# A change to a kernel

A Trainium2 kernel in raw Bass. Each change is traced through the code before it is run; then its result is given, and at the end why.

## The inputs

From the reference program:

~~~python
kernel_name = 'mk_perceiver_d1_seqx_r4_20a85d'
~~~

The reference program's inputs, by name, type and shape:

~~~text
x: float32 [8, 64, 256]
ctx_768: float32 [8, 1601, 192]
mask_BxS2_bk0: bool [8, 1601]
L0_xattn_ln_x_g: float32 [192]
L0_xattn_ln_x_b: float32 [192]
L0_xattn_ln_l_g: float32 [256]
L0_xattn_ln_l_b: float32 [256]
L0_xattn_qn_g: float32 [64]
L0_xattn_kn_g: float32 [64]
L0_xattn_Wq: float32 [256, 256]
L0_xattn_Wkv: float32 [512, 192]
L0_xattn_Wlkv: float32 [512, 256]
L0_xattn_Wo: float32 [256, 256]
L0_xattn_bo: float32 [256]
L0_attn_mu0: float32 [256]
L0_attn_W_x0: float32 [160, 256]
L0_attn_W_x2: float32 [256, 160]
L0_attn_x_bias: float32 [5, 256]
L0_attn_W_r: float32 [128, 256]
L0_attn_W_w1: float32 [64, 256]
L0_attn_W_w2: float32 [128, 64]
L0_attn_b_w2: float32 [128]
L0_attn_W_k: float32 [128, 256]
L0_attn_W_v: float32 [256, 256]
L0_attn_W_g: float32 [256, 256]
L0_attn_bonus: float32 [4, 32]
L0_attn_gn_weight: float32 [256]
L0_attn_gn_bias: float32 [256]
L0_attn_W_o: float32 [256, 256]
L0_ffn_gate_w: float32 [16, 256]
L0_ffn_e_bias: float32 [16]
L0_ffn_gate_proj: float32 [16, 128, 256]
L0_ffn_up_proj: float32 [16, 128, 256]
L0_ffn_down_proj: float32 [16, 256, 128]
L0_ffn_shared_gate_w: float32 [128, 256]
L0_ffn_shared_up_w: float32 [128, 256]
L0_ffn_shared_down_w: float32 [256, 128]
~~~

## The kernel

This version passes the check below. Parts that the changes do not touch are left out, as marked.

~~~python
from contextlib import ExitStack
import numpy as np
import concourse.bass as bass
from concourse import mybir
F32 = mybir.dt.float32
F32R = mybir.dt.float32r
BF16 = mybir.dt.bfloat16
U8 = mybir.dt.uint8
I32 = mybir.dt.int32
ALU = mybir.AluOpType
ACT = mybir.ActivationFunctionType
AX = mybir.AxisListType
P = 128
B, T, D = 8, 64, 256
S, DC = 1601, 192
H, DH = 4, 64
NT = B * T // P
# ... lines 18 to 22 left out
ROW = DC + 1
# ... lines 24 to 27 left out
NG = (FULL + 1) // 2 + 1
NPAIR = H // 2
NE, INTER, TOPK, TOPG, NGRP = 16, 128, 4, 2, 4
# ... lines 31 to 55 left out
def build(nc, a, out):
    x_dram = a["x"].rearrange("b t d -> (b t) d").rearrange("(i p) d -> p i d", p=P)
    out_dram = out.rearrange("b t d -> (b t) d").rearrange("(i p) d -> p i d", p=P)
    with ExitStack() as ctx:
        def sb(name, shape, dt=F32):
            return ctx.enter_context(nc.sbuf_tensor(name, shape, dt))
        def sem(name):
            return ctx.enter_context(nc.semaphore(name))
        bank = ctx.enter_context(nc.psum_tensor("bank", [P, 8, 512], F32))
        ps = [bank[:, i, :] for i in range(8)]
# ... lines 66 to 80 left out
        ident = sb("ident", [P, P])
# ... lines 82 to 95 left out
        ones = sb("ones", [P, P])
# ... lines 97 to 106 left out
        qkg = sb("qkg", [P, 1])
        wo = sb("wo", [P, 2, D])
        bo = sb("bo", [1, D])
        wx0 = sb("wx0", [P, 2, 160])
# ... lines 111 to 128 left out
        xT = sb("xT", [P, 2, B * T])
# ... lines 130 to 141 left out
        vlat, qb, part_max, at = carve(at, (P, NT, D), (P, B * NPAIR, P), (P, 2, D))
        wkv_raw, wq, wlkv, qk, _ = carve(at_temp, (P, 2, 2 * D), (P, 2, D), (P, 2, 2 * D), (P, 2, NT, D))
        klT = big[:].rearrange("p i d -> p (i d)").rearrange("p (a k) -> p a k", a=NPAIR)
        wkT = sb("wkT", [P, NPAIR, 194])
# ... lines 146 to 156 left out
        qmax = sb("qmax", [P, NPAIR])
        lsum = sb("lsum", [P, NPAIR])
        rl = sb("rl", [P, NPAIR])
        side = sb("side", [P, 1922])
        ysb, olat, yT, diag, mbc, row_max_part, _ = carve(0, (P, NPAIR, ROW), (P, NPAIR, P), (P, 2, NPAIR, P), (P, NPAIR, P), (P, D), (P, D), of=side)
        wt, xpb, fe, _ = carve(0, (65, B * T), (32, B * T), (P, 12, NT, NE), of=side)
        experts, at = carve(0, (P, NE + 1, 3 * 2 * INTER))
        ed = experts[:, :, 4 * INTER:]
        delta, at = carve(at, (P, 2, B * T))
        at_mixed = at
        *mixed, at_tmix = carve(at, *[(P, 2, B * T)] * 5)
        aT, _ = carve(at_mixed, (P, NT, H, P))
        sil0, sil1, inter0, inter1, at_pw = carve(at_mixed, *[(P, B * T)] * 4)
        sil, inter = [sil0, sil1], [inter0, inter1]
        *tmix, at = carve(at_tmix, *[(P, B * T)] * 2)
        on, _ = carve(at_tmix - 2 * 2 * B * T, (P, NT, D))
        rblk1, _ = carve(at_tmix, (P, H, NT, P // 2))
        xpa, rT, rkT, ew, vn, sgT, ex, ruk, rblk0, at = carve(
            at, (P, B * T), (P, B * T), (P, B * T), (P, NT, 128), (P, NT, D), (P, 2, B * T), (P, LEVELS, B * T), (P, B * T), (P, H, NT, P // 2))
# ... lines 176 to 184 left out
        x_in = sem("x_in"); lat_in = sem("lat_in"); setup_in = sem("setup_in"); mixer_in = sem("mixer_in"); expert_in = sem("expert_in")
        ctx_in = [[sem(f"ctx_in{i}_{k}") for k in range(2)] for i in range(4)]; ctxT_in = [sem(f"ctxT_in{i}") for i in range(2)]; sd_in = [sem(f"sd_in{i}") for i in range(2)]
        mask_in_sem = sem("mask_in_sem"); stored = sem("stored")
        pool_const = sem("pool_const"); ones_ready = sem("ones_ready"); mask_ready = sem("mask_ready")
        ln_stats = sem("ln_stats"); ln_aggr = sem("ln_aggr"); ln_rstd = sem("ln_rstd"); ln_out = sem("ln_out")
        tok_T = sem("tok_T"); tok_T_evac = sem("tok_T_evac")
        wkv_scaled = sem("wkv_scaled"); wkv_sums = sem("wkv_sums"); wkv_ready = sem("wkv_ready"); keyq_const = sem("keyq_const"); qkg_ready = sem("qkg_ready"); wk_split = sem("wk_split")
# ... lines 192 to 198 stand in the diff
        sdT_mm = sem("sdT_mm"); sdT_evac = sem("sdT_evac")
        sd_rest = sem("sd_rest"); xs_split = sem("xs_split"); xs_rest = sem("xs_rest"); xs_early = sem("xs_early"); xs_small = sem("xs_small"); xs_side = sem("xs_side"); side_in = [sem(f"side_in{i}") for i in range(3)]
        k_mm = sem("k_mm"); k_sq = sem("k_sq"); k_ss = sem("k_ss"); k_r = sem("k_r"); s_norm = sem("s_norm"); s_max = sem("s_max")
        ls_mm = sem("ls_mm"); ls_evac = sem("ls_evac")
        max_ready = sem("max_ready"); maxT_mm = sem("maxT_mm"); max_diag = sem("max_diag"); mbc_mm = sem("mbc_mm"); mbc_evac = sem("mbc_evac")
        shifted = sem("shifted"); exp_done = sem("exp_done")
        y_part = sem("y_part"); y_mm = sem("y_mm"); y_evac = sem("y_evac"); olat_mm = sem("olat_mm"); olat_evac = sem("olat_evac")
        yT_mm = sem("yT_mm"); yT_evac = sem("yT_evac"); o_mm = sem("o_mm"); o_evac = sem("o_evac")
        res_mm = sem("res_mm"); res_add = sem("res_add")
        d_ready = sem("d_ready"); xx_ready = sem("xx_ready"); xp_mm = sem("xp_mm"); xp_act = sem("xp_act")
        wx2_zero = sem("wx2_zero"); wx2_in = sem("wx2_in"); mu_mm = sem("mu_mm"); mu_use = sem("mu_use"); mixed_even = sem("mixed_even"); mixed_odd = sem("mixed_odd")
        r_mm = sem("r_mm"); r_evac = sem("r_evac"); kk_mm = sem("kk_mm"); kk_evac = sem("kk_evac")
        w1_mm = sem("w1_mm"); w1_act = sem("w1_act"); w2_mm = sem("w2_mm"); w2_act = sem("w2_act")
        v_mm = sem("v_mm"); v_evac = sem("v_evac"); g_mm = sem("g_mm"); g_act = sem("g_act")
        e_mm = sem("e_mm"); e_act = sem("e_act"); ruk_ready = sem("ruk_ready"); dc_mm = sem("dc_mm")
        wv_centred = sem("wv_centred"); r_block = sem("r_block"); dc_evac = sem("dc_evac"); vd_ready = sem("vd_ready"); a_zero = sem("a_zero"); left_ready = sem("left_ready"); right_ready = sem("right_ready"); a_mm = sem("a_mm"); a_pick = sem("a_pick")
        av_mm = sem("av_mm"); o_sq = sem("o_sq")
        gn_var = sem("gn_var"); gn_r = sem("gn_r"); o_gated = sem("o_gated"); oT2_mm = sem("oT2_mm"); oT2_evac = sem("oT2_evac"); oT2_ready = sem("oT2_ready")
        gu_high = sem("gu_high"); gu_low = sem("gu_low"); ed_high = sem("ed_high"); ed_low = sem("ed_low")
        x_high = sem("x_high"); x_low = sem("x_low"); inter_high = sem("inter_high"); inter_low = sem("inter_low")
        gate_mm = sem("gate_mm"); gate_exp = sem("gate_exp"); comb_ready = sem("comb_ready")
        gu_mm = sem("gu_mm"); silu = sem("silu"); inter_ready = sem("inter_ready"); down_mm = sem("down_mm"); acc_done = sem("acc_done")
        pool_tick = sem("pool_tick"); vec_tick = sem("vec_tick")
# ... lines 222 to 234 left out
        groups = B * NG
        LEAD = NG + 5
        SHIFT = NG + 2
        SUM = NG + 4
        steps = groups + 2 * NG
        def lat_rows(b):
            return slice(T * (b % 2), T * (b % 2) + T)
# ... lines 242 to 249 left out
        ORDER = [1, 0, 2, 3, 4]
# ... lines 251 to 256 left out
        def _(sp):
# ... lines 258 to 319 left out
            for u in range(groups):
# ... lines 321 to 323 left out
                if g == 0 and b + 2 < B:
                    if b + 2 >= 4:
                        sp.wait_ge(y_part, NG * (b - 2) + 3)
                    else:
                        sp.wait_ge(fold_mm, 4)
                        sp.wait_ge(lat_nT, 4)
# ... lines 330 to 339 left out
                if 2 * NG <= u < 2 * NG + len(mixer_weights):
                    dst, src = mixer_weights[u - 2 * NG]
                    sp.dma_start(dst, src).then_inc(mixer_in, 16)
# ... lines 343 to 346 left out
            wait_lows(sp, groups - 1)
            sp.wait_ge(xs_side, groups)
            sp.wait_ge(y_mm, B - 2)
            sp.wait_ge(k_ss, groups)
# ... lines 351 to 358 left out
        MIXER = 18 * 16
        EXPERT = 3 * 16
        @block.gpsimd
        def _(pool):
# ... lines 363 to 368 left out
            pool.memset(ones[:], 1.0).then_inc(ones_ready, 1)
# ... lines 370 to 375 left out
            pool.memset(qb[:], 0.0).then_inc(pool_const, 1)
# ... lines 377 to 382 left out
            def context_scales(b):
# ... lines 384 to 389 left out
                pool.tensor_tensor(csd[:], cve[:, k], crs[:, k], ALU.mult).then_inc(ctx_ready, 2)
            def mask_bias():
                pool.wait_ge(mask_in_sem, 16)
                pool.tensor_scalar(mask_flat[:], mask_in[:], 1.0, -MASKED, ALU.subtract, ALU.mult).then_inc(mask_ready, 1)
# ... lines 394 to 416 left out
            def rstd_twice():
                pool.wait_ge(ln_aggr, 1)
                v, w = twice[:, 0], twice[:, 1]
                then(pool.tensor_scalar(v, mv[:, :, 1], LN_EPS, None, ALU.add))
                then(pool.tensor_tensor(v, v, neg_half[:, 0:NT], ALU.pow))
                then(pool.tensor_tensor(w, v, v, ALU.mult))
                then(pool.tensor_tensor(w, w, mv[:, :, 1], ALU.mult))
                then(pool.tensor_scalar(w, w, LN_EPS, None, ALU.add))
                then(pool.tensor_tensor(w, w, neg_half[:, 0:NT], ALU.pow))
                pool.tensor_tensor(rs[:], v, w, ALU.mult).then_inc(ln_rstd, 1)
# ... lines 427 to 435 left out
            for u in range(groups):
                b, g = divmod(u, NG)
                if u + 2 < groups:
# ... lines 439 to 444 left out
                if u == 0:
                    pool.wait_ge(fold_mm, 4)
                    pool.wait_ge(vlat_mm, 2)
                    pool.wait_ge(lat_nT, 4)
                    for i in (2, 3):
                        last = pool.memset(xh[i][:, :, DC:DC + 1], 1.0)
                    last.then_inc(wx2_zero, 1)
                if u == 6 * NG + 1:
                    rstd(1)
            rstd(2)
# ... lines 455 to 461 stand in the diff
                if k == 3:
                    pool.wait_ge(r_mm, 1)
                    pool.wait_ge(w1_mm, 1)
                    pool.memset(aT.rearrange("p i h t -> p (i h t)"), 0.0).then_inc(a_zero, 1)
            pool.wait_ge(dc_evac, 1)
            pool.wait_ge(v_evac, 2)
            pool.wait_ge(tok_T, 3)
            pool.tensor_tensor(vd.rearrange("p i (h d) -> p (i h) d", h=H), vn.rearrange("p i (h d) -> p (i h) d", h=H),
                               dcoef[:].rearrange("p i h -> p (i h)").unsqueeze(2).broadcast_to([P, NT * H, DH]), ALU.mult).then_inc(vd_ready, 1)
# ... lines 471 to 476 left out
            for h in range(2):
                pool.wait_ge(gn_var, h + 1)
                part = slice(2 * H * h, 2 * H * (h + 1))
                then(pool.tensor_scalar(hs[:, 2, part], hs[:, 1, part], 1.0 / DH, LN_EPS, ALU.mult, ALU.add))
# ... lines 481 to 492 left out
        def _(pe):
            def mm(out_, l, r, start=True, stop=True, shared=False):
                return nc.tensor.matmul(out_, l, r, start=start, stop=stop, skip_group_check=shared)
            def keep_warm(to, n):
                for _ in range(n):
                    mm(to[:, 0:2 * P], ident[:], wo[:, 0, :])
            LATENT_BANK = (2, 3, 6, 7)
            def weight_sums():
                pe.wait_ge(pool_const, 1)
                pe.wait_ge(wkv_scaled, 1)
                for c in range(2):
                    mm(ps[4][:], ones[0:CH[c], :], wkv[0:CH[c], c, :], c == 0, c == 1)
# ... lines 505 to 507 left out
            def turn_latents():
                pe.wait_ge(ln_out, NT)
                for i in range(NT):
                    for c in range(2):
                        last = nc.tensor.transpose(ps[c][:, i * P:(i + 1) * P], big[:, i, c * P:(c + 1) * P], ident[:])
                last.then_inc(tok_T, 1)
            def latent_queries(i):
                pe.wait_ge(tok_T_evac, 2)
                pe.wait_ge(lat_in, LATENT)
                to = ps[LATENT_BANK[i]]
                for c in range(2):
                    mm(to[:, 0:D], xT[:, c, i * P:(i + 1) * P], wq[:, c, :], c == 0, c == 1)
                for c in range(2):
                    last = mm(to[:, D:2 * D], xT[:, c, i * P:(i + 1) * P], wlkv[:, c, 0:D], c == 0, c == 1)
                last.then_inc(lat_mm, 1)
            def latent_values(k):
                for i in (2 * k, 2 * k + 1):
                    for c in range(2):
# ... lines 526 to 537 stand in the diff
                    for c in range(2):
                        last = nc.tensor.transpose(ps[4][:, pair * 194 + c * P:pair * 194 + c * P + TWIN[c]],
                                                   wkv[0:TWIN[c], c, pair * P:(pair + 1) * P], ident[0:TWIN[c], 0:TWIN[c]])
                last.then_inc(wkT_mm, 1)
            def turn_sd(b):
                pe.wait_ge(ctx_ready, 2 * (b + 1))
                if b == 1:
                    pe.wait_ge(ls_evac, 1)
                elif b:
                    pe.wait_ge(mbc_evac, b - 1)
                to = misc if b else ps[5]
                nc.tensor.transpose(to[0:FULL + 1, 0:P], csd[:], ident[:]).then_inc(sdT_mm, 1)
            def fold_queries():
                pe.wait_ge(wkT_evac, 1)
# ... lines 552 to 557 stand in the diff
                if b == 4:
                    pe.wait_ge(sdT_evac, 3)
                else:
                    pe.wait_ge(o_evac, 2 * (b - 4))
                for c in range(2):
                    for pair in range(NPAIR):
                        last = mm(misc[0:TWIN[c], (2 * c + pair) * P:(2 * c + pair + 1) * P], wkT[:, pair, c * P:c * P + TWIN[c]], qb[:, b * NPAIR + pair, :])
                last.then_inc(refold_mm, 1)
            def keys(n):
# ... lines 567 to 585 left out
                for i, t in enumerate(tiles(g)):
                    for s, (x_, w_) in enumerate(((0, 0), (0, 1), (2, 2), (3, 3), (1, 0))):
# ... lines 588 to 590 left out
            def latent_scores(b):
                if b == 0:
                    pe.wait_ge(lat_kT_evac, 1)
                for pair in range(NPAIR):
                    last = mm(spare_bank(b)[lat_rows(b), pair * P:(pair + 1) * P], klT[:, pair, b * T:(b + 1) * T], qb[:, b * NPAIR + pair, :])
                last.then_inc(ls_mm, 1)
            def turn_max(b):
# ... lines 598 to 606 left out
                for pair in range(NPAIR):
                    last = nc.tensor.transpose(misc[:, pair * P:(pair + 1) * P], row_max_part[:, pair * P:(pair + 1) * P], ident[:])
                last.then_inc(maxT_mm, 1)
            def spread_max(b):
                pe.wait_ge(max_diag, b + 1)
                mm(misc[:, 0:D], ones[:], diag[:].rearrange("p j k -> p (j k)")).then_inc(mbc_mm, 1)
            def context_sum(m):
# ... lines 614 to 617 left out
                for t in tiles(g):
                    r = rows(t)
                    for pair in range(NPAIR):
                        last = mm(y_bank[:, pair * D:pair * D + ROW], sn[b % 2][0:r, t, pair * P:(pair + 1) * P], xh[b % 4][0:r, t, :],
                           t == 0 and pair == 0, False, shared=True)
                last.then_inc(y_part, 1)
                if g == NG - 1:
                    for pair in range(NPAIR):
                        last = mm(y_bank[:, pair * D + ROW:pair * D + ROW + 1], lat_tile(b)[:, pair * P:(pair + 1) * P], ones[lat_rows(b), 0:1],
                                  False, pair == NPAIR - 1, shared=True)
                    last.then_inc(y_mm, 1)
            def latent_out(b):
# ... lines 630 to 635 left out
                for pair in range(NPAIR):
                    last = mm(misc[:, pair * P:(pair + 1) * P], lat_tile(b)[:, pair * P:(pair + 1) * P], vlat[lat_rows(b), b // 2, pair * P:(pair + 1) * P])
                last.then_inc(olat_mm, 1)
            def turn_sum(b):
# ... lines 640 to 643 left out
                for c in range(2):
                    for pair in range(NPAIR):
                        last = nc.tensor.transpose(misc[0:HEIGHT[c], (2 * c + pair) * P:(2 * c + pair + 1) * P], ysb[:, pair, c * P:c * P + HEIGHT[c]], ident[:])
                last.then_inc(yT_mm, 1)
            def head_out(b):
                pe.wait_ge(yT_evac, 2 * (b + 1))
                for pair in range(NPAIR):
                    to = misc[:, pair * P:(pair + 1) * P]
                    v = slice(D + pair * P, D + (pair + 1) * P)
                    mm(to, wkv[:, 0, v], yT[:, 0, pair, :], True, False)
                    mm(to, wkv[0:HEIGHT[1], 1, v], yT[0:HEIGHT[1], 1, pair, :], False, False)
                    last = mm(to, olat[:, pair, :], ident[:], False, True)
                last.then_inc(o_mm, 1)
            def project(i, to):
                pe.wait_ge(o_evac, 4 * (i + 1) if i else 8)
                if i == 0:
                    pe.wait_ge(mixer_in, MIXER)
                for c in range(NPAIR):
                    mm(to, oT[:, c, i * P:(i + 1) * P], wo[:, c, :], c == 0, False)
                last = mm(to, ones_row, bo[:], False, True)
                if i % 2:
                    last.then_inc(res_mm, 1)
            def turn_tokens(k, to):
                pe.wait_ge(ln_out, normed(1 + k))
                for i in (2 * (k % 2), 2 * (k % 2) + 1):
# ... lines 669 to 682 stand in the diff
            weight_sums()
            turn_latents()
            for i in range(NT):
                latent_queries(i)
            turn_key_weights()
            latent_values(0)
            latent_values(1)
            turn_sd(0)
            turn_queries()
            fold_queries()
            for u in range(steps):
                b, g = divmod(u, NG)
                if u < groups:
                    keys(u)
                if g == 0 and b < B:
                    latent_scores(b)
                if g == 0 and 2 <= b <= 5:
                    refold_queries(b + 2)
                if g == 0 and b == 6:
                    project(0, misc[:, 0:D])
# ... lines 703 to 716 stand in the diff
                    spread_max(b - 1)
                if g == 3 and 2 <= b <= B + 1:
                    latent_out(b - 2)
                if g == 4 and b == 7:
# ... lines 721 to 731 stand in the diff
                for c in range(2):
                    s = 2 * k + c
                    if s >= 4:
                        pe.wait_ge(mu_use, s - 3)
                    if i < 4:
# ... lines 737 to 739 left out
            def wait_mixed(k):
                pe.wait_ge(mixed_even, k + 1)
                pe.wait_ge(mixed_odd, k + 1)
# ... lines 743 to 746 left out
            for c in range(2):
                last = mm(ps[5][0:64, :], ww1[:, c, :], mixed[1][:, c, :], c == 0, c == 1)
# ... lines 749 to 751 left out
            for c in range(2):
                last = mm(ps[4][:], wr[:, c, :], mixed[0][:, c, :], c == 0, c == 1)
# ... lines 754 to 760 left out
            for c in range(2):
                last = mm(ps[6][:], wk[:, c, :], mixed[2][:, c, :], c == 0, c == 1)
# ... lines 763 to 774 left out
            pe.wait_ge(mu_use, 10)
# ... lines 776 to 779 left out
            def values(k):
                wait_mixed(3)
                pe.wait_ge(wv_centred, 1)
                for i in (2 * k, 2 * k + 1):
                    for c in range(2):
                        last = mm(ps[k][:, (i % 2) * D:(i % 2 + 1) * D], mixed[3][:, c, i * P:(i + 1) * P], wv[:, c, :], c == 0, c == 1)
# ... lines 786 to 823 left out
            def turn_gated(half):
                pe.wait_ge(o_gated, half + 1)
                for i in (2 * half, 2 * half + 1):
                    for c in range(2):
                        last = nc.tensor.transpose(ps[6 + half][:, c * 2 * P + (i % 2) * P:c * 2 * P + (i % 2 + 1) * P], on[:, i, c * P:(c + 1) * P], ident[:])
# ... lines 829 to 847 left out
            keep_warm(ps[0], 5)
# ... lines 849 to 852 left out
            keep_warm(ps[0], 5)
            pe.wait_ge(v_evac, 2)
            turn_tokens(2, ps[4])
            def router(half):
                pe.wait_ge(tok_T_evac, 5 + half)
                for i in (2 * half, 2 * half + 1):
                    for c in range(2):
                        last = mm(ps[6][:, i * NE:(i + 1) * NE], xT[:, c, i * P:(i + 1) * P], gatew[:, c, :], c == 0, c == 1)
# ... lines 861 to 863 left out
            keep_warm(ps[7], 2)
            PASSES = ((0, 0), (1, 0), (0, 1))
            def gate_up(e, half):
# ... lines 867 to 870 left out
                part = slice(half * 2 * P, (half + 1) * 2 * P)
                for j in range(2):
                    for s, (x_, w_) in enumerate(PASSES):
                        for c in range(2):
                            last = mm(ps[2 * e + j][:, part], gu_part[e][w_][:, j, c * INTER:(c + 1) * INTER], x_part[x_][:, c, part], s == 0 and c == 0, s == 2 and c == 1)
                    if half:
                        last.then_inc(gu_mm, 1)
            gate_up(0, 0)
            turn_tokens(3, ps[5])
            gate_up(1, 0)
# ... lines 881 to 886 stand in the diff
                for i in range(NT):
                    if e >= 2 and i % 2 == 0:
                        pe.wait_ge(acc_done, (e - 2) * NT + i + 2)
                    for s, (x_, w_) in enumerate(PASSES):
                        last = mm(ps[4 + 2 * (e % 2) + i // 2][:, (i % 2) * D:(i % 2 + 1) * D], inter_part[x_][:, i * P:(i + 1) * P], down_part[e % 2][w_], s == 0, s == 2)
# ... lines 892 to 894 left out
            for e in range(2, NE + 1):
                pe.wait_ge(inter_ready, e - 1)
                pe.wait_ge(gu_low, e + 1)
                for j in range(2):
                    for s, (x_, w_) in enumerate(PASSES):
# ... lines 900 to 905 left out
        def _(act):
            A = nc.scalar.activation
            def evac_latents():
                act.wait_ge(setup_in, SETUP)
                act.wait_ge(tok_T, 1)
                for c in range(2):
                    A(xT[:, c, :], ps[c][:], ACT.Identity, bias=lnl_b[:, c:c + 1], scale=lnl_g[:, c:c + 1]).then_inc(tok_T_evac, 1)
            def square_latents(i):
                act.wait_ge(lat_mm, i + 1)
                A(kn_sq(i), ps[(2, 3, 6, 7)[i]][:], ACT.Square).then_inc(lat_sq, 1)
            def evac_values(k):
                act.wait_ge(vlat_mm, k + 1)
# ... lines 918 to 929 stand in the diff
                act.wait_ge(fold_mm, j + 1)
                A(keyq[0:TWIN[c], 2 * c, 1:5, pair * P:(pair + 1) * P], ps[FOLD_BANK[j]][0:TWIN[c], :].rearrange("p (b q) -> p b q", b=4), ACT.Copy).then_inc(fold_high, 1)
            def refold_high_part(b):
                act.wait_ge(refold_mm, b - 3)
                for c in range(2):
                    last = A(keyq[0:TWIN[c], 2 * c, b % 4 + 1, :], misc[0:TWIN[c], 2 * c * P:2 * (c + 1) * P], ACT.Copy)
                last.then_inc(refold_high, 1)
            def twin(lo, hi):
                for j in range(2):
                    last = A(keyq[96:P, 2 + j, lo:hi, :], keyq[32 * j:32 * j + 32, 2, lo:hi, :].bitcast(F32), ACT.Copy)
                last.then_inc(key_twin, 1)
            def evac_sd(b):
# ... lines 942 to 944 left out
                A(sd_part[:, 0, :], (misc if b else ps[5])[0:FULL + 1, 0:P], ACT.Copy)
                A(sdT[:], (misc if b else ps[5])[0:FULL + 1, 0:P], ACT.Copy).then_inc(sdT_evac, 1)
            def split_high(n):
# ... lines 948 to 955 left out
                A(xs[n % 3][:, 0, 0:k], ctxT[b % 2][:, 0, 256 * g:256 * g + k], ACT.Copy).then_inc(xs_split, 1)
            def split_small(n):
# ... lines 958 to 961 left out
                A(xs[n % 3][0:96, 2:4, 0:k], ctxT[b % 2][0:96, 1:2, 256 * g:256 * g + k].broadcast_to([96, 2, k]), ACT.Copy).then_inc(xs_small, 1)
            def scale_context(n):
# ... lines 964 to 968 left out
                for t in tiles(g):
                    A(xh[b % 4][0:rows(t), t, 0:DC], xh[b % 4][0:rows(t), t, 0:DC], ACT.Copy, scale=crs[0:rows(t), b % 2, t:t + 1])
# ... lines 971 to 985 left out
            def evac_max(b):
# ... lines 987 to 989 left out
                A(mbc[:], misc[:, 0:D], ACT.Copy).then_inc(mbc_evac, 1)
            def evac_latent_scores(b):
# ... lines 992 to 995 left out
                A(lat_tile(b), spare_bank(b)[lat_rows(b), 0:D], ACT.Copy, scale=DH ** -0.5).then_inc(ls_evac, 1)
            def evac_turned_sum(b):
                act.wait_ge(yT_mm, b + 1)
                for c in range(2):
                    A(yT[0:HEIGHT[c], c, :, :], misc[0:HEIGHT[c], 2 * c * P:2 * (c + 1) * P].rearrange("p (j q) -> p j q", j=NPAIR), ACT.Copy).then_inc(yT_evac, 1)
            def evac_heads(b):
                act.wait_ge(o_mm, b + 1)
                for h in range(2):
                    part = slice(h * DH, (h + 1) * DH)
                    A(oT[part, :, b * T:(b + 1) * T], misc[part, 0:2 * P].rearrange("p (j k) -> p j k", j=NPAIR)[:, :, h * T:(h + 1) * T], ACT.Copy).then_inc(o_evac, 1)
            def evac_tokens(k, bank):
                act.wait_ge(tok_T, 2 + k)
                A(xT[:, :, (k % 2) * 2 * P:(k % 2 + 1) * 2 * P], bank[:].rearrange("p (c k) -> p c k", c=2), ACT.Copy).then_inc(tok_T_evac, 1)
            def first_tanh(half):
                part = slice(half * 2 * P, (half + 1) * 2 * P)
                act.wait_ge(xp_mm, half + 1)
# ... lines 1012 to 1019 left out
            A(wkT[:], ps[4][:, 0:388].rearrange("p (j k) -> p j k", j=NPAIR), ACT.Copy).then_inc(wkT_evac, 1)
# ... lines 1021 to 1064 left out
            act.wait_ge(mixer_in, MIXER)
# ... lines 1066 to 1071 left out
            A(rT[:], ps[4][:], ACT.Copy).then_inc(r_evac, 1)
# ... lines 1073 to 1078 left out
            A(rkT[:], ps[6][:], ACT.Copy).then_inc(kk_evac, 1)
            for s in range(2 * NT):
# ... lines 1081 to 1084 left out
                A(ex[:, first:last_lv, i * P:(i + 1) * P], ps[4 + s % 4][:, 0:n * P].rearrange("p (l n) -> p l n", l=n), ACT.Exp, scale=-1.0).then_inc(e_act, 1)
            for j in range(2):
                act.wait_ge(v_mm, j + 1)
                A(vn[:, 2 * j:2 * j + 2, :], ps[j][:], ACT.Copy).then_inc(v_evac, 1)
                if j == 0:
                    act.wait_ge(dc_mm, 1)
                    A(dcoef[:].rearrange("p i h -> p (i h)"), ps[3][:, 0:NT * H], ACT.Copy).then_inc(dc_evac, 1)
# ... lines 1092 to 1094 left out
            def gate_up_high(e):
                if e >= 2:
                    act.wait_ge(gu_mm, 2 * (e - 1))
                A(gu_part[e % 2][0].rearrange("p a b -> p (a b)"), experts[:, e, 0:512], ACT.Copy).then_inc(gu_high, 1)
            def down_high(e):
                if e >= 2:
                    act.wait_ge(down_mm, 2 * (e - 1))
                A(down_part[e % 2][0], ed[:, e, :], ACT.Copy).then_inc(ed_high, 1)
# ... lines 1103 to 1110 left out
            for half in range(2):
                act.wait_ge(oT2_mm, half + 1)
                for c in range(2):
                    A(oT2[:, c, half * 2 * P:(half + 1) * 2 * P], ps[6 + half][:, c * 2 * P:(c + 1) * 2 * P], ACT.Identity,
                      bias=gnb[:, c:c + 1], scale=gnw[:, c:c + 1]).then_inc(oT2_evac, 1)
            for half in range(2):
                evac_tokens(2 + half, ps[4 + half])
                part = slice(half * 2 * P, (half + 1) * 2 * P)
                A(x_part[0][:, :, part], ps[4 + half][:].rearrange("p (c k) -> p c k", c=2), ACT.Copy).then_inc(x_high, 1)
            act.wait_ge(gate_mm, 2)
            A(fe[:, 0], ps[6][:, 0:NT * NE], ACT.Exp, scale=-1.0).then_inc(gate_exp, 1)
            for e in range(NE + 1):
# ... lines 1123 to 1131 left out
                A(inter_part[0], inter[e % 2][:], ACT.Copy).then_inc(inter_high, 1)
# ... lines 1133 to 1135 left out
        def _(dve):
# ... lines 1137 to 1150 left out
            def norm_apply(n, src, dst):
                dve.wait_ge(ln_rstd, n + 1)
                for i in range(*NORMS[n]):
                    V.tensor_scalar(dst[:, i, :], src[:, i, :], mv[:, i, 0:1], rs[:, i:i + 1], ALU.subtract, ALU.mult).then_inc(ln_out, 1)
# ... lines 1155 to 1157 left out
            def group_stats(n):
# ... lines 1159 to 1165 left out
                for i, t in enumerate(tiles(g)):
# ... lines 1167 to 1169 left out
                for i, t in enumerate(tiles(g)):
                    last = V.bn_aggr(cmv[0:rows(t), b % 2, t, :], cst[0:rows(t), n % 2, i, :])
                if g in (2, NG - 1):
                    last.then_inc(caggr, 1)
            def latent_sums(i):
                dve.wait_ge(lat_sq, i + 1)
                sq = kn_sq(i).rearrange("p (j h d) -> p j h d", j=2, h=H)
                for j in range(2):
# ... lines 1178 to 1189 stand in the diff
                    last = V.tensor_copy(klT[:, pair, :], ps[6 + pair][:])
                last.then_inc(lat_kT_evac, 1)
            def fold_low_part(j):
                pair, c = divmod(j, 2)
                dve.wait_ge(fold_high, j + 1)
                part = slice(pair * P, (pair + 1) * P)
# ... lines 1196 to 1209 left out
            def key_sums(n):
# ... lines 1211 to 1215 left out
                then(V.tensor_reduce(kss[0:r, n % 2, 0:k].rearrange("p t h -> p (t h)"), ksq[n % 2][0:r, 0:k, :].rearrange("p t (h d) -> p (t h) d", h=H), AX.X, ALU.add))
                if g == 0:
                    dve.wait_ge(ctx_ready, 2 * (b + 1))
                V.scalar_tensor_tensor(kg_[0:r, n % 2, 0:k], cve[0:r, b % 2, 2 * g:2 * g + k].unsqueeze(2).broadcast_to([r, k, H]), DH * 1e-16,
                                       kss[0:r, n % 2, 0:k], ALU.mult, ALU.max).then_inc(k_ss, 1)
            def norm_scores(n):
# ... lines 1222 to 1226 left out
                V.tensor_tensor(sn[b % 2][0:r, 2 * g:2 * g + k, :].rearrange("p t (h q) -> p t h q", h=H),
                                bank[0:r, key_banks(n):key_banks(n) + k, D:2 * D].rearrange("p t (h q) -> p t h q", h=H),
                                kr[0:r, n % 2, 0:k].unsqueeze(3).broadcast_to([r, k, H, T]), ALU.mult).then_inc(s_norm, 1)
# ... lines 1230 to 1249 left out
            def max_diagonal(b):
                dve.wait_ge(maxT_mm, b + 1)
                then(V.tensor_reduce(qmax[:], misc[:, 0:D].rearrange("p (j k) -> p j k", j=NPAIR), AX.X, ALU.max))
                V.tensor_tensor(diag[:], ident[:].unsqueeze(1).broadcast_to([P, NPAIR, P]), qmax[:].unsqueeze(2).broadcast_to([P, NPAIR, P]), ALU.mult).then_inc(max_diag, 1)
# ... lines 1254 to 1263 left out
            def evac_sum(b):
# ... lines 1265 to 1270 left out
                V.tensor_tensor(ysb[:], y[:, :, 0:ROW], rl[:].unsqueeze(2).broadcast_to([P, NPAIR, ROW]), ALU.mult).then_inc(y_evac, 1)
            def evac_latent_out(b):
# ... lines 1273 to 1275 left out
                V.tensor_tensor(olat[:], misc[:, 0:2 * P].rearrange("p (j d) -> p j d", j=NPAIR), rl[:].unsqueeze(2).broadcast_to([P, NPAIR, P]), ALU.mult).then_inc(olat_evac, 1)
            def residual_stats(half, from_):
                tl = slice(2 * half, 2 * half + 2)
                dve.wait_ge(res_mm, half + 1)
                V.tensor_tensor(X[:, tl, :], X[:, tl, :], from_.rearrange("p (i d) -> p i d", i=2), ALU.add).then_inc(res_add, 1)
                dve.wait_ge(res_add, half + 1)
                norm_stats(1 + half, X)
            def differences(half):
                dve.wait_ge(tok_T_evac, 3 + half)
                part = slice(half * 2 * P, (half + 1) * 2 * P)
                for c in range(2):
                    xv = xT[:, c, part].rearrange("p (b t) -> p b t", t=T)
                    dv = delta[:, c, part].rearrange("p (b t) -> p b t", t=T)
                    V.tensor_tensor(dv[:, :, 1:T], xv[:, :, 0:T - 1], xv[:, :, 1:T], ALU.subtract)
                    V.tensor_scalar(dv[:, :, 0:1], xv[:, :, 0:1], -1.0, None, ALU.mult).then_inc(d_ready, 1)
                for c in range(2):
                    dve.wait_ge(d_ready, 2 * half + c + 1)
                    V.scalar_tensor_tensor(mixed[0][:, c, part], delta[:, c, part], mu0[:, c:c + 1], xT[:, c, part], ALU.mult, ALU.add).then_inc(xx_ready, 1)
# ... lines 1294 to 1301 left out
            for c in range(2):
                last = V.tensor_scalar(wkv[0:CH[c], c, :], wkv_raw[0:CH[c], c, :], lnx_g[0:CH[c], c:c + 1], None, ALU.mult)
            last.then_inc(wkv_scaled, 1)
            V.tensor_tensor(qkg[:], qg[:], kg[:], ALU.mult).then_inc(qkg_ready, 1)
# ... lines 1306 to 1309 left out
            for c in range(2):
                last = V.scalar_tensor_tensor(wkv[0:CH[c], c, :], ps[4][0:CH[c], :], -1.0 / DC, wkv[0:CH[c], c, :], ALU.mult, ALU.add)
# ... lines 1312 to 1320 left out
                last = V.tensor_copy(keyq[96:P, 2 + j, 0, :], keyq[32 * j:32 * j + 32, 2, 0, :].bitcast(F32))
            last.then_inc(wk_split, 1)
            for n in range(1, NG):
                group_stats(n)
            for i in range(NT):
# ... lines 1326 to 1331 stand in the diff
            for n in range(NG, LEAD):
                group_stats(n)
            for u in range(steps):
                b, g = divmod(u, NG)
                if u == 6 * NG + 1:
# ... lines 1337 to 1340 left out
                if g not in (2, 3) and 0 <= u - SHIFT < groups:
                    shift_scores(u - SHIFT)
                if g == 4 and 2 <= b <= B + 1:
                    evac_latent_out(b - 2)
                if u < groups:
# ... lines 1346 to 1353 left out
                    max_diagonal(b - 1)
                if g in (2, 3) and 0 <= u - SHIFT < groups:
                    shift_scores(u - SHIFT)
                if 0 <= u - 1 < groups:
                    norm_scores(u - 1)
# ... lines 1359 to 1365 stand in the diff
            dve.wait_ge(mixer_in, MIXER)
            by_head = lambda v: v[:].rearrange("p c (h d) -> p (c h) d", h=H)
            then(V.tensor_reduce(wv_mean[:, 0, :], by_head(wv), AX.X, ALU.add))
            then(V.tensor_scalar(wv_mean[:, 1, :], wv_mean[:, 0, :], 1.0 / DH, None, ALU.mult))
            V.tensor_tensor(by_head(wv), by_head(wv), wv_mean[:, 1, :].unsqueeze(2).broadcast_to([P, 2 * H, DH]), ALU.subtract).then_inc(wv_centred, 1)
            for k, i in enumerate(ORDER):
                for c in range(2):
                    s = 2 * k + c
                    dve.wait_ge(mu_mm, s + 1)
                    if c == 1 and k:
                        dve.wait_ge(mixed_odd, k)
                    V.scalar_tensor_tensor(tmix[c][:], ps[s % 4][:], xbias[:, c, i:i + 1], delta[:, c, :], ALU.add, ALU.mult).then_inc(mu_use, 1)
# ... lines 1378 to 1383 stand in the diff
            V.scalar_tensor_tensor(ruk[:], rT[:], bonus[:, 0:1], rkT[:], ALU.mult, ALU.mult).then_inc(ruk_ready, 1)
            def left_side(lv):
                if lv == 3:
                    dve.wait_ge(e_act, 2 * NT)
                left = lambda v: v.rearrange("p (n s m) -> p n s m", s=2, m=1 << lv)[:, :, 0]
                V.tensor_tensor(left(ex[:, lv, :]), left(ex[:, lv, :]), left(rkT), ALU.mult).then_inc(left_ready, 1)
            def right_side(lv):
                if lv in (1, 3):
                    dve.wait_ge(e_act, NT * (lv // 3 + 1))
                if lv == 1:
                    dve.wait_ge(r_block, 1)
                    dve.wait_ge(mixed_odd, 5)
# ... lines 1396 to 1399 left out
                for k in range(2):
                    last = V.tensor_tensor(rblk[lv % 2][:, 2 * k:2 * k + 2].rearrange("p h i q -> p h (i q)").rearrange("p h (n m) -> p h n m", m=m),
                                           each.unsqueeze(1).broadcast_to([P, 2, B * T // (2 * m), m]),
                                           rhead[k].rearrange("p h (n s m) -> p h n s m", s=2, m=m)[:, :, :, 1], ALU.mult)
# ... lines 1404 to 1415 left out
            def variance(half):
                dve.wait_ge(o_sq, half + 1)
                V.tensor_reduce(hs[:, 1, 2 * H * half:2 * H * (half + 1)], heads(big, half), AX.X, ALU.add).then_inc(gn_var, 1)
            def normalise(half):
                part = slice(2 * H * half, 2 * H * (half + 1))
                dve.wait_ge(gn_r, half + 1)
                V.tensor_tensor(heads(on, half), ps[4 + half][:].rearrange("p (x d) -> p x d", d=DH),
                                hs[:, 2, part].unsqueeze(2).broadcast_to([P, 2 * H, DH]), ALU.mult).then_inc(o_gated, 1)
            def gate(half):
                dve.wait_ge(oT2_evac, 2 * (half + 1))
                dve.wait_ge(g_act, 2)
                part = slice(half * 2 * P, (half + 1) * 2 * P)
                V.tensor_tensor(oT2[:, :, part], oT2[:, :, part], sgT[:, :, part], ALU.mult).then_inc(oT2_ready, 1)
            def residual_mixer(half):
                tl = slice(2 * half, 2 * half + 2)
                dve.wait_ge(res_mm, 3 + half)
                V.tensor_tensor(acc[:, tl, :], X[:, tl, :], ps[2 + half][:].rearrange("p (i d) -> p i d", i=2), ALU.add).then_inc(res_add, 1)
# ... lines 1433 to 1437 left out
            def tokens_low(half):
                dve.wait_ge(x_high, half + 1)
                part = slice(half * 2 * P, (half + 1) * 2 * P)
                V.tensor_tensor(x_part[1][:, :, part], xT[:, :, part], x_part[0][:, :, part].bitcast(F32), ALU.subtract).then_inc(x_low, 1)
# ... lines 1442 to 1459 left out
            def gated(e):
                dve.wait_ge(silu, e + 1)
                dve.wait_ge(gu_mm, 2 * e + 2)
                V.tensor_tensor(inter[e % 2][:], sil[e % 2][:], ps[2 * (e % 2) + 1][:], ALU.mult).then_inc(inter_ready, 1)
# ... lines 1464 to 1466 left out
            def accumulate(e, tls):
                for i in tls:
# ... lines 1469 to 1472 left out
                    if e >= 1:
                        V.scalar_tensor_tensor(acc[:, i, :], y, fe[:, 7, i, e - 1:e], acc[:, i, :], ALU.mult, ALU.add).then_inc(acc_done, 1)
                    else:
                        V.tensor_tensor(acc[:, i, :], acc[:, i, :], y, ALU.add).then_inc(acc_done, 1)
# ... lines 1477 to 1479 left out
            then(V.tensor_scalar(flat(1), flat(0), 1.0, None, ALU.add))
            then(V.reciprocal(flat(2), flat(1)))
            then(V.tensor_tensor(F(3), F(2), ebias[:].unsqueeze(1).broadcast_to([P, NT, NE]), ALU.add))
# ... lines 1483 to 1492 left out
            then(V.tensor_tensor(G(7), G(4), G(5), ALU.add))
            def ranks(src, n, table, w_, dst):
                other = src.unsqueeze(2).broadcast_to([P, NT, n, n])
                own = src.unsqueeze(3).broadcast_to([P, NT, n, n])
                V.tensor_tensor(w_[0], other, own, ALU.is_gt)
                then(V.tensor_tensor(w_[1], other, own, ALU.is_equal))
                m_ = lambda k: w_[k].rearrange("p i a b -> p i (a b)")
                then(V.tensor_tensor(m_(1), m_(1), table.unsqueeze(1).broadcast_to([P, NT, n * n]), ALU.mult))
# ... lines 1501 to 1510 stand in the diff
                gated_low(1)
                accumulate(0, range(NT))
            def third():
                gated(2)
                gated_low(2)
            then(V.tensor_scalar(flat(5), flat(4), 0.0, None, ALU.add))
# ... lines 1517 to 1525 left out
            then(V.scalar_tensor_tensor(flat(6), flat(8), TAKEN, flat(2), ALU.is_equal, ALU.mult))
            then(V.tensor_reduce(hs[:, 0, 0:NT], F(6), AX.X, ALU.add))
            then(V.tensor_scalar(hs[:, 0, 4:4 + NT], hs[:, 0, 0:NT], 1e-20, None, ALU.add))
            then(V.reciprocal(hs[:, 0, 8:8 + NT], hs[:, 0, 4:4 + NT]))
            then(V.tensor_scalar(hs[:, 0, 12:12 + NT], hs[:, 0, 8:8 + NT], 2.5, None, ALU.mult))
            then(V.tensor_tensor(F(7), F(6), hs[:, 0, 12:12 + NT].unsqueeze(2).broadcast_to([P, NT, NE]), ALU.mult))
            accumulate(1, range(NT))
            for e in range(3, NE + 1):
                gated(e)
# ... lines 1535 to 1538 left out
def kernel(**inputs):
# ... lines 1540 to 1543 left out
    halves = lambda k, n: f[k].reshape(2, n).T
# ... lines 1545 to 1553 left out
    for k, src in (("t_Wkv", "L0_xattn_Wkv"), ("t_Wq", "L0_xattn_Wq"), ("t_Wlkv", "L0_xattn_Wlkv"), ("t_Wo", "L0_xattn_Wo"),
# ... lines 1555 to 1557 left out
        arrays[k] = np.ascontiguousarray(f[src].T)
# ... lines 1559 to 1575 left out
~~~

## The check

Each version is built for the chip and then run in the instruction-level simulator with its race detector on. The run must end, and the outputs must be finite and agree with the reference within bounds. A version can fail by a data race, a semaphore race, a deadlock, NaN or inf, wrong values, a read of memory that it has not written, or a refusal by the build. The simulator fills memory that was never written with NaN and refuses most reads of bytes that still belong to an earlier tile.

## Change 1, to the kernel above

~~~diff
--- before.py
+++ after.py
@@ -192,7 +192,7 @@
         wkT_mm = sem("wkT_mm"); wkT_evac = sem("wkT_evac")
         lat_mm = sem("lat_mm"); vlat_mm = sem("vlat_mm"); vlat_evac = sem("vlat_evac")
         lat_sq = sem("lat_sq"); lat_ss = sem("lat_ss"); lat_r = sem("lat_r"); lat_n = sem("lat_n")
-        lat_nT = sem("lat_nT"); lat_nT_evac = sem("lat_nT_evac"); lat_kT_evac = sem("lat_kT_evac")
+        lat_nT = sem("lat_nT"); lat_nT_evac = sem("lat_nT_evac"); lat_kT_evac = sem("lat_kT_evac"); second_evac = sem("second_evac")
         fold_mm = sem("fold_mm"); fold_high = sem("fold_high"); fold_low = sem("fold_low")
         refold_mm = sem("refold_mm"); refold_high = sem("refold_high"); refold_low = sem("refold_low"); key_twin = sem("key_twin")
         cstat = sem("cstat"); caggr = sem("caggr"); ctx_ready = sem("ctx_ready")
@@ -455,7 +455,7 @@
             pool.wait_ge(o_evac, 2 * B)
             pool.wait_ge(ln_rstd, 3)
             then(pool.memset(wt[64:65, :], 1.0))
-            for k, i in enumerate(ORDER):
+            for k, i in list(enumerate(ORDER))[1:]:
                 pool.wait_ge(mu_use, 2 * k + 2)
                 pool.tensor_tensor(mixed[i][:, 1, :], tmix[1][:], xT[:, 1, :], ALU.add).then_inc(mixed_odd, 1)
                 pool.wait_ge(mixed_odd, k + 1)
@@ -526,12 +526,25 @@
                         last = mm(ps[k][:, (i % 2) * D:(i % 2 + 1) * D], xT[:, c, i * P:(i + 1) * P], wlkv[:, c, D:2 * D], c == 0, c == 1)
                 last.then_inc(vlat_mm, 1)
             def turn_queries():
+                def turn(j, pair, i):
+                    return nc.tensor.transpose(ps[LATENT_BANK[2 * j + pair]][:, i * P:(i + 1) * P], qk[:, j, i, pair * P:(pair + 1) * P], ident[:])
                 pe.wait_ge(lat_n, 2)
-                for j in range(2):
-                    for pair in range(NPAIR):
-                        for i in range(NT):
-                            last = nc.tensor.transpose(ps[LATENT_BANK[2 * j + pair]][:, i * P:(i + 1) * P], qk[:, j, i, pair * P:(pair + 1) * P], ident[:])
-                        last.then_inc(lat_nT, 1)
+                for pair in range(NPAIR):
+                    for i in (0, 1):
+                        turn(0, pair, i)
+                pe.wait_ge(wkT_evac, 1)
+                for _ in range(10):
+                    mm(ps[4][:, 0:P], ones[:], ones[:])
+                pe.wait_ge(lat_n, 3)
+                for pair in range(NPAIR):
+                    for i in (2, 3):
+                        last = turn(0, pair, i)
+                    last.then_inc(lat_nT, 1)
+                pe.wait_ge(lat_n, 4)
+                for pair in range(NPAIR):
+                    for i in range(NT):
+                        last = turn(1, pair, i)
+                    last.then_inc(lat_nT, 1)
             def turn_key_weights():
                 pe.wait_ge(wkv_ready, 3)
                 for pair in range(NPAIR):
@@ -552,6 +565,8 @@
                 pe.wait_ge(lat_nT_evac, 1)
                 pe.wait_ge(sdT_evac, 1)
                 for pair in range(NPAIR):
+                    if pair:
+                        pe.wait_ge(second_evac, 1)
                     for c in range(2):
                         mm(ps[FOLD_BANK[2 * pair + c]][0:TWIN[c], :], wkT[:, pair, c * P:c * P + TWIN[c]], qb[:, pair:pair + 4 * NPAIR:NPAIR, :]).then_inc(fold_mm, 1)
             def refold_queries(b):
@@ -669,14 +684,16 @@
                     for c in range(2):
                         last = nc.tensor.transpose(to[:, c * 2 * P + (i % 2) * P:c * 2 * P + (i % 2 + 1) * P], big[:, i, c * P:(c + 1) * P], ident[:])
                 last.then_inc(tok_T, 1)
-            def first_rates(half):
+            def first_rates(half, k):
                 part = slice(half * 2 * P, (half + 1) * 2 * P)
                 pe.wait_ge(xx_ready, 2 * (half + 1))
                 for c in range(2):
-                    mm(ps[2 * half][:, 0:2 * P], wx0[:, c, 0:P], mixed[0][:, c, part], c == 0, c == 1)
-                for c in range(2):
-                    last = mm(ps[2 * half + 1][0:32, 0:2 * P], wx0[:, c, P:160], mixed[0][:, c, part], c == 0, c == 1)
-                last.then_inc(xp_mm, 1)
+                    if k == 0:
+                        mm(ps[2 * half][:, 0:2 * P], wx0[:, c, 0:P], mixed[0][:, c, part], c == 0, c == 1)
+                    else:
+                        last = mm(ps[2 * half + 1][0:32, 0:2 * P], wx0[:, c, P:160], mixed[0][:, c, part], c == 0, c == 1)
+                if k:
+                    last.then_inc(xp_mm, 1)
             pe.wait_ge(ones_ready, 1)
             for _ in range(24):
                 mm(misc[:, 0:P], ones[:], ones[:])
@@ -703,14 +720,19 @@
                     project(1, misc[:, D:2 * D])
                 if g == 0 and b == B:
                     project(2, ps[5][:, 0:D])
-                if g == 3 and b + 1 < B:
-                    turn_sd(b + 1)
+                if g == 5 and b == B + 1:
+                    pe.wait_ge(mixer_in, MIXER)
+                    first_rates(0, 0)
                 if g == 5 and 2 <= b <= B + 1:
                     turn_sum(b - 2)
+                if g == 5 and b == B + 1:
+                    first_rates(0, 1)
                 if g == 6 and 2 <= b <= B + 1:
                     head_out(b - 2)
                 if 0 <= u - SUM < groups:
                     context_sum(u - SUM)
+                if g == 3 and b + 1 < B:
+                    turn_sd(b + 1)
                 if g == 1 and 1 <= b <= B:
                     turn_max(b - 1)
                 if g == 2 and 1 <= b <= B:
@@ -721,11 +743,11 @@
                     pe.wait_ge(olat_evac, 6)
                     turn_tokens(0, misc)
             project(3, ps[5][:, D:2 * D])
-            first_rates(0)
-            keep_warm(ps[6], 4)
+            keep_warm(ps[6], 11)
             turn_tokens(1, ps[4])
-            keep_warm(ps[6], 3)
-            first_rates(1)
+            keep_warm(ps[6], 6)
+            first_rates(1, 0)
+            first_rates(1, 1)
             pe.wait_ge(xp_act, 4)
             def rates(k):
                 i = ORDER[k]
@@ -881,6 +903,7 @@
             router(1)
             gate_up(0, 1)
             gate_up(1, 1)
+            keep_warm(ps[7], 3)
             def down(e):
                 pe.wait_ge(inter_low, e + 1)
                 pe.wait_ge(ed_low, e + 1)
@@ -918,12 +941,11 @@
                 A(vlat[:, 2 * k:2 * k + 2, :].rearrange("p i d -> p (i d)"), ps[k][:], ACT.Copy).then_inc(vlat_evac, 1)
             def evac_queries():
                 act.wait_ge(qkg_ready, 1)
-                for pair in range(NPAIR):
-                    act.wait_ge(lat_nT, pair + 1)
-                    for h in range(2):
-                        part = slice(h * DH, (h + 1) * DH)
-                        last = A(qb[part, pair::NPAIR, h * T:(h + 1) * T], ps[2 + pair][part, :].rearrange("p (b t) -> p b t", b=B), ACT.Copy,
-                                 scale=qkg[part, 0:1])
+                act.wait_ge(lat_nT, 1)
+                for h in range(2):
+                    part = slice(h * DH, (h + 1) * DH)
+                    last = A(qb[part, 0::NPAIR, h * T:(h + 1) * T], ps[2][part, :].rearrange("p (b t) -> p b t", b=B), ACT.Copy,
+                             scale=qkg[part, 0:1])
                 last.then_inc(lat_nT_evac, 1)
             def fold_high_part(j):
                 pair, c = divmod(j, 2)
@@ -1178,12 +1200,19 @@
                     V.tensor_reduce(qkss[:, (j * NT + i) * H:(j * NT + i + 1) * H], sq[:, j], AX.X, ALU.add).then_inc(lat_ss, 1)
             def scale_latents(half):
                 dve.wait_ge(lat_r, half + 1)
-                for i in (2 * half, 2 * half + 1):
-                    for j in range(2):
+                for j in range(2):
+                    for i in (2 * half, 2 * half + 1):
                         last = V.tensor_tensor(qk[:, j, i, :].rearrange("p (h d) -> p h d", h=H),
                                                ps[(2, 3, 6, 7)[i]][:, j * D:(j + 1) * D].rearrange("p (h d) -> p h d", h=H),
                                                qkr[:, (j * NT + i) * H:(j * NT + i + 1) * H].unsqueeze(2).broadcast_to([P, H, DH]), ALU.mult)
-                last.then_inc(lat_n, 1)
+                    last.then_inc(lat_n, 1)
+            def evac_second_queries():
+                dve.wait_ge(qkg_ready, 1)
+                dve.wait_ge(lat_nT, 2)
+                for h in range(2):
+                    part = slice(h * DH, (h + 1) * DH)
+                    last = V.tensor_scalar(qb[part, 1::NPAIR, h * T:(h + 1) * T], ps[3][part, :].rearrange("p (b t) -> p b t", b=B), qkg[part, 0:1], None, ALU.mult)
+                last.then_inc(second_evac, 1)
             def evac_latent_keys():
                 for pair in range(NPAIR):
                     dve.wait_ge(lat_nT, 3 + pair)
@@ -1326,6 +1355,7 @@
                 latent_sums(i)
             scale_latents(0)
             scale_latents(1)
+            evac_second_queries()
             evac_latent_keys()
             for j in range(4):
                 fold_low_part(j)
@@ -1359,7 +1389,8 @@
                     running_max(u - 1)
                 if u + LEAD < groups:
                     group_stats(u + LEAD)
-            differences(0)
+                if u == groups - 1 + SHIFT:
+                    differences(0)
             residual_stats(1, ps[5])
             norm_apply(2, X, big)
             differences(1)
@@ -1378,6 +1409,9 @@
                     if c == 1:
                         dve.wait_ge(mu_use, s)
                         V.tensor_tensor(mixed[i][:, 0, :], tmix[0][:], xT[:, 0, :], ALU.add).then_inc(mixed_even, 1)
+                        if k == 0:
+                            dve.wait_ge(mu_use, 2)
+                            V.tensor_tensor(mixed[i][:, 1, :], tmix[1][:], xT[:, 1, :], ALU.add).then_inc(mixed_odd, 1)
                         dve.wait_ge(mixed_even, k + 1)
             dve.wait_ge(r_evac, 1)
             dve.wait_ge(kk_evac, 1)
@@ -1501,10 +1535,10 @@
                 then(V.tensor_tensor(m_(1), m_(1), m_(0), ALU.add))
                 then(V.tensor_reduce(dst, w_[1].rearrange("p i a b -> p (i a) b"), AX.X, ALU.add))
             gwv = [gw[:, k].rearrange("p i (a b) -> p i a b", a=4) for k in range(2)]
+            gated(0)
             ranks(fg[:, 7], NGRP, gbefore[:], gwv, fg[:, 0].rearrange("p i g -> p (i g)"))
             then(V.tensor_scalar(fg[:, 1].rearrange("p i g -> p (i g)"), fg[:, 0].rearrange("p i g -> p (i g)"), float(TOPG), None, ALU.is_lt))
             then(V.tensor_tensor(flat(4).rearrange("p (g e) -> p g e", e=4), q4, G(1).broadcast_to([P, NT * NGRP, 4]), ALU.mult))
-            gated(0)
             gated_low(0)
             def second():
                 gated(1)
~~~

### Trace

1. Hunks in diff order.
- New semaphore `second_evac`.
- Pool's mixed loop drops k=0 (`mixed_odd`, `tmix[1]`, `mixed[1]`).
- `turn_queries` is split by `lat_n` 2/3/4, with ten warm matmuls into `ps[4]`.
- `fold_queries` waits `second_evac` before pair 1.
- `first_rates(half, k)` is split (banks 0/1 and 2/3, `xp_mm`).
- In the PE loop, `turn_sd` goes below `context_sum` (`misc`), and `first_rates(0, ·)` enters at g=5, b=B+1.
- `keep_warm(ps[6])` counts become 11 and 6, and `keep_warm(ps[7], 3)` is new.
- ACT `evac_queries` keeps pair 0 only. `scale_latents` goes j-major and increments `lat_n` four times. DVE `evac_second_queries` reads `ps[3]` and writes `qb`.
- `differences(0)` enters the DVE loop; DVE takes over `mixed_odd` for k=0; `gated(0)` moves before `ranks`.

2. `lat_n`. Half 0 gives 1 (j=0) and 2 (j=1), reading banks 2 and 3. Half 1 gives 3 and 4, reading banks 6 and 7. PE writes `turn(0, pair, 0/1)` to banks 2 and 3 after `pe.wait_ge(lat_n, 2)`, when DVE has finished them. ACT squares of those banks come earlier, since `latent_sums` waits `lat_sq` for each i. `qk[:, 0, 2..3]` is complete at 3. Banks 6 and 7 are written only after 4, when half 1's last read is done.

3. Do the warm matmuls disturb a bank? They write `ps[4][:, 0:P]`, whose last content is the turned key weights, read by `A(wkT[:], ps[4][:, 0:388]...)`. `pe.wait_ge(wkT_evac, 1)` stands in front. The transposes parked in banks 2 and 3 lie in other banks, so no bits or data there change. ACT must evacuate `wkT` before `evac_queries`, or PE and ACT would block each other. The `wkT` line is printed but the call of `evac_queries` is left out, so its place is not shown.

4. `lat_nT` increments: pair 0 gives 1, pair 1 gives 2, then 3 and 4 for j=1. ACT waits 1 and reads `ps[2]`; DVE waits 2 and reads `ps[3]`; `evac_latent_keys` waits 3 and 4. DVE runs `evac_second_queries` after both `scale_latents`, so PE has `lat_n` 4 and cannot be stuck on DVE. `qkg_ready` was raised by DVE earlier.

5. Operands of the new `V.tensor_scalar`: one PSUM input `ps[3][part, :]` as [64, 8, 64], a [64, 1] fp32 scalar `qkg[part]`, output `qb[part, 1::2, h*T:(h+1)*T]` as [64, 8, 64]. One PSUM tensor input is legal for VectorE and the shapes match. The zero background of `qb` comes from Pool's memset with `pool_const`, which PE awaited in `weight_sums` long before `lat_nT` 2. ACT writes 0::2 and DVE writes 1::2, disjoint.

6. Fold. Pair 0 reads `qb[:, 0:8:2]` after `lat_nT_evac` 1; pair 1 reads 1:9:2 after `second_evac` 1. Could pair 0's output land in bank 3 while DVE reads it? `FOLD_BANK` is left out, so this stays unshown. The waits on `wkT_evac` and `sdT_evac` fit banks 4 and 5 for pair 0. `latent_scores(0)` also reads odd pairs, but waits `lat_kT_evac`, which DVE raises after `second_evac`.

7. Loop constants: FULL=12, NG=7, groups=56, SHIFT=9, SUM=11, steps=70. `turn_sd(b+1)` at u=7b+3 now follows `context_sum(7(b-2)+6)`. First trips: u=3 and 10 have no `context_sum`; u=17 has m=6. Its scores are shifted at DVE step u-2. The sd just turned serves batch b+1, whereas the sum serves b-2, so no data need runs backward. `latent_out` and `turn_max` still follow `turn_sd`, so the order of `misc` writers is unchanged. ACT's loop order, which decides where exp stands against `evac_sd`, is left out.

8. `differences(0)` runs at u=64 (b=9, g=1). It waits `tok_T_evac` 3. PE's `turn_tokens(0, misc)` is at g=4, b=7, u=53, after `olat_evac` 6, and DVE does `evac_latent_out(5)` at u=53, before u=64. No cycle.

9. Are the bytes of `delta` and `mixed[0]` free at u=64? Experts take 17·768 = 13056 words, `delta` ends at 14080, `mixed[0]` at 15104. Still live until u=66 are `xh[3]`, `sn[1]` and `vlat`. The earlier layout is left out, but SP's `y_mm` B-2 wait stands among the waits printed before the end of its stream, which fits the first two `xh` buffers lying low. The turned sum of batch 6 is taken by PE at u=61, so DVE's `evac_sum(6)` has met `y_mm` 7 by about then. An overlap with `xh[0..2]` is therefore closed; one with `xh[3]` or `sn[1]` would race. The printed lines do not show such an overlap.

10. `first_rates(0, 0)` at u=68 waits `mixer_in` MIXER and `xx_ready` 2, raised at DVE u=64. Banks 0 and 1: the last `keys(55)` is at u=55, the last `norm_scores(55)` at DVE u=56, ahead of `xx_ready` on the in-order VectorE queue. `xp_mm` 1 rises now before `head_out(7)`. Could ACT's first tanh overwrite `xpb`, which lies on `olat` and `yT` in `side`? It runs on ACT's FIFO; its call is unseen, but it has to follow `evac_heads(7)`, which waits `o_mm` 8, for this to close. The ACT stream is not altered there.

11. After the loop, `project(3, ...)` waits `o_evac` 16 and `keep_warm(ps[6], 11)` merely repeats former writes. `first_rates(1, 0)` and `(1, 1)` write banks 2 and 3 with one `xp_mm` increment, total 2, as `first_tanh` expects.

12. `mixed_odd`. k=0: DVE writes `tmix[1]` (`mu_use` 2), waits 2, writes `mixed[1][:, 1, :]`, `mixed_odd` 1. k=1, c=1: DVE waits `mixed_odd` 1 before `mu_use` 4; Pool's first increment waits `mu_use` 4. So the wait for 1 can only be met by DVE, and 2..5 by Pool, total 5 as `dve.wait_ge(mixed_odd, 5)` needs. Pool's waits `o_evac` 16 and `ln_rstd` 3, behind which the k=0 write no longer stands, reach DVE through `res_mm` 2 (`project(3)`) and `norm_apply(2)`. Pool's `aT` memset still waits `w1_mm`, after PE has read `mixed[1]`.

13. `keep_warm(ps[7], 3)` after `gate_up(1, 1)`: bank 7 was last read in the `oT2` evacuation, already behind `keep_warm(ps[7], 2)`. `down(1)` writes it later on the same engine. `gate_up` uses banks 0..3.

14. `gated(0)` earlier: it waits `silu` 1 and `gu_mm` 2. `gate_up(0, 1)` needs lows that DVE must issue. Between the old and new place stand only `ranks` and two `then` operations, none of which PE or ACT needs for expert 0. `inter[0]` does not feed `ranks`.

15. Weighing: no fault is shown by the printed lines. The riskiest new access is the DVE write of `delta`/`mixed[0]` at u=64; `y_mm` 7 closes it if only `xh[0..2]` lie there. Next comes pair 0's fold bank. The `mixed_odd` handover is closed by `dve.wait_ge(mixed_odd, k)`. The forecast is a pass, with a race as the chief alternative.

Verdict before the run: it passes the check (chance of passing: 77 in 100).

### Result

The version passed the check.

## Why change 1 passed

A near version read memory that it had not written, or went out of bounds:

~~~text
RuntimeError: Attempt to read data for sbuf tensor wo (id: 23) accessed memory that's uninitialized
~~~

From that version to this one:

~~~diff
--- before.py
+++ after.py
@@ -534,5 +534,6 @@
                         turn(0, pair, i)
                 pe.wait_ge(wkT_evac, 1)
-                keep_warm(ps[4], 6)
+                for _ in range(10):
+                    mm(ps[4][:, 0:P], ones[:], ones[:])
                 pe.wait_ge(lat_n, 3)
                 for pair in range(NPAIR):
~~~

The easiest place to break is the warm-up block put between the two halves of `turn_queries`. It runs early on PE, before `fold_queries` and the main loop, so each operand must already have been written. The block reads only `ones`: `mm(ps[4][:, 0:P], ones[:], ones[:])`. Pool fills it with `pool.memset(ones[:], 1.0).then_inc(ones_ready, 1)`, and PE runs `pe.wait_ge(ones_ready, 1)` before its first matmuls. The output is safe too: `pe.wait_ge(wkT_evac, 1)` stands in front, so ACT has read the turned key weights out of bank 4.

The near version called `keep_warm(ps[4], 6)` there. That helper streams `wo[:, 0, :]` as its moving operand, and the message names `wo` as uninitialized. A discarded product still reads its operands. The load of `wo` is in left-out lines; likely it belongs to the mixer weights, since `project(0, ...)` runs `pe.wait_ge(mixer_in, MIXER)` before its first use of `wo`. The message itself settles that `wo` was unwritten at the read. The printed `keep_warm` calls in the passing kernel all stand behind `project(0, ...)` on PE's program order, so that wait protected them.

The deciding rule, that a plain matmul's read of never-written memory fails, comes from the stated check and the message.

The trace in hindsight. The forecast was right. The trace reached it without the main risk: step 3 asked whether the warm matmuls disturb a bank and whether PE and ACT would block each other, and never who had written their operand `ones`. Its bank argument holds. The operand is covered by the `ones_ready` wait at the start of PE's stream, which the trace does not quote. Steps 3, 6, 7, 9 and 10 rested on left-out lines: the place of the `evac_queries` call, `FOLD_BANK`, ACT's loop order around `evac_sd`, the earlier layout against `xh[3]` and `sn[1]`, and the first tanh call. The pass settles that the simulator found no deadlock or race from these on the simulated schedule; behaviour on a chip is not run.

To carry over. When filler matmuls are added early in a PE stream, check that every operand they read has been written and waited for by then, as well as that the target bank is free; a helper safe later may read a weight not yet loaded.
